# A change to a kernel

A Trainium2 kernel in raw Bass. Each change is traced through the code before it is run; then its result is given, and at the end why.

## The inputs

The reference program's inputs, by name, type and shape:

~~~text
x: float32 [128, 32, 256]
ctx_1024: float32 [128, 257, 256]
L0_xattn_wq: float32 [256, 256]
L0_xattn_wk: float32 [256, 256]
L0_xattn_wv: float32 [256, 256]
L0_attn_W_in: float32 [1024, 256]
L0_attn_b_in: float32 [1024]
L0_attn_W_gate: float32 [512, 256]
L0_attn_b_gate: float32 [512]
L0_attn_W_out: float32 [256, 512]
L0_attn_b_out: float32 [256]
L0_attn_A_log: float32 [512, 16]
L0_attn_B_mat: float32 [512, 16]
L0_attn_C_mat: float32 [512, 16]
L0_attn_D_vec: float32 [512]
L0_ffn_W_fc: float32 [1024, 256]
L0_ffn_ln_w: float32 [1024]
L0_ffn_ln_b: float32 [1024]
L0_ffn_W_proj: float32 [256, 1024]
L1_xattn_Wq: float32 [256, 256]
L1_xattn_bq: float32 [256]
L1_xattn_Wk: float32 [256, 256]
L1_xattn_bk: float32 [256]
L1_xattn_Wv: float32 [256, 256]
L1_xattn_bv: float32 [256]
L1_xattn_scale: float32 [1, 1, 256]
L1_attn_W_q: float32 [256, 256]
L1_attn_W_k: float32 [256, 256]
L1_attn_W_v: float32 [256, 256]
L1_attn_W_o: float32 [256, 256]
L1_attn_W_down_kv: float32 [256, 64]
L1_attn_W_up_k: float32 [64, 256]
L1_attn_W_up_v: float32 [64, 256]
L1_ffn_w1: float32 [1024, 256]
L1_ffn_b1: float32 [1024]
L1_ffn_w2: float32 [256, 1024]
L1_ffn_b2: float32 [256]
~~~

## The kernel

This version passes the check below. Parts that the changes do not touch are left out, as marked.

~~~python
from contextlib import ExitStack
import numpy as np
import concourse.bass as bass
from concourse import mybir
F32 = mybir.dt.float32
F32R = mybir.dt.float32r
BF16 = mybir.dt.bfloat16
ALU = mybir.AluOpType
ACT = mybir.ActivationFunctionType
AX_X = mybir.AxisListType.X
ds = bass.ds
P = 128
B = 128
T = 32
# ... lines 15 to 17 left out
GB = P // T
NG = B // GB
SG = 4
NS = NG // SG
SB = SG * GB
TS = SG * P
EI = 512
# ... lines 25 to 36 stand in the diff
HH = 8
HF = 1024
FC = HF // P
LN_EPS = 1e-5
K_EPS = 1e-6
LAG = SG
STEPS = NG + LAG + 1
RING = 6
MAGIC = 12582912.0
class Chain:
    def __init__(self, eng, sem, base=0):
        self.eng, self.sem, self.base, self.n = eng, sem, base, 0
    def __call__(self, ins):
        self.n += 1
        ins.then_inc(self.sem, 1)
        self.eng.wait_ge(self.sem, self.base + self.n)
def apart(eng):
    eng.nop(nofuse=True)
def perceiver(nc, a, out):
# ... lines 56 to 58 left out
    def sb(name, shape, dt=F32):
        return alloc(ctx, name, shape, dt)
    def sem(name):
        return ctx.enter_context(nc.semaphore(name))
    with ctx:
        x_mid = nc.dram_tensor("x_mid", (NG * P, D), F32, kind="Internal").ap()
# ... lines 65 to 73 left out
        ident = sb("ident", [P, P])
# ... lines 75 to 79 left out
        sums, tot, thr, nthr, gam = (sb(n, [P, 4]) for n in "sums tot thr nthr gam".split())
        ones = sb("ones", [P, P])
        nhalf = sb("nhalf", [P, 4])
        roots = sb("roots", [P, 8])
        s_nat = [sem(f"w2_nat{i}") for i in range(4)]
        s_abs, s_sum, s_sign, s_sign_links = (sem(n) for n in "w2_abs w2_sum w2_sign w2_sign_links".split())
# ... lines 86 to 94 left out
def loop1(nc, a, outer, alloc, g):
    stack = ExitStack()
    counted = []
    def sb(name, shape, dt=F32):
        return alloc(stack, name, shape, dt)
    def sem(name):
        s = stack.enter_context(nc.semaphore(name))
        counted.append(s)
        return s
    with stack:
# ... lines 105 to 109 left out
        w_oT = sb("w_oT", [P, CB, D])
        kbias = sb("kbias", [P, 2, D], BF16)
        ones_b = sb("ones_b", [P, P], BF16)
        epi = sb("epi", [P, D])
        bout = sb("bout", [P, D])
        cols = sb("cols", [P, 4 * CB + 2 * CB * NST])
        d_vec, b_x, b_dl, b_gh = (cols[:, k * CB:(k + 1) * CB] for k in range(4))
        a_neg = cols[:, 4 * CB:4 * CB + CB * NST].rearrange("p (c n) -> p c n", c=CB)
        w_st = cols[:, 4 * CB + CB * NST:].rearrange("p (c n) -> p c n", c=CB)
# ... lines 119 to 125 stand in the diff
        s26 = [sb(f"s26_{i}", [P, 8]) for i in range(2)]
        rat = [sb(f"rat{i}", [P, 8]) for i in range(2)]
        rk = [sb(f"rk{i}", [P, 4]) for i in range(2)]
        Gs = sb("Gs", [P, DC, GB, D])
        kvt = sb("kvt", [P, GB, DC, T])
        kse = sb("kse", [P, D])
        xcur = [sb(f"xcur{i}", [P, D]) for i in range(2)]
        xT = sb("xT", [P, DC, TS])
        qT = sb("qT", [P, DC, TS])
        bst = sb("bst", [P, 6])
        mv0, mv1 = sb("mv0", [P, 2]), sb("mv1", [P, 2])
        ve0, ve1 = sb("ve0", [P, 1]), sb("ve1", [P, 1])
        rstd0, rstd1 = sb("rstd0", [P, 1]), sb("rstd1", [P, 1])
        mx, nbias = sb("mx", [P, 1]), sb("nbias", [P, 1])
        negm, rsum, rinv = (sb(n, [P, 1]) for n in "negm rsum rinv".split())
# ... lines 141 to 148 left out
        dx = sb("dx", [P, TS])
        gate = sb("gate", [P, TS])
        abuf = [sb(f"abuf{i}", [P, 2, TS]) for i in range(2)]
        gL = [sb(f"gL{i}", [P, 2, TS]) for i in range(2)]
        gV = [gL[1], sb("gV", [P, 2, TS])]
        gP = [sb(f"gP{i}", [P, 2, TS]) for i in range(3)]
        yac = sb("yac", [P, 2, TS])
        yg = sb("yg", [P, CB, TS])
        v = {**g, **locals()}
        v["sems"] = {n: sem(n) for n in (
            "xb_ready xo_ready x0_bst x0_var x0_rstd x_bst x_var x_rstd nbias_ready lnh_ready hT_full hT_ready q_full q_ready xT_in "
# ... lines 160 to 166 stand in the diff
        prologue1(nc, a, v, sem)
        main1(nc, a, v)
        with nc.Block() as block:
            @block.gpsimd
            def _(pool):
                for s in counted:
# ... lines 173 to 181 stand in the diff
    wqT = yg[:, 2, :].rearrange("p (c n) -> p c n", c=DC)
    wkT = yg[:, 3, :].rearrange("p (c n) -> p c n", c=DC)
    ab, ey, w1, dd = (gP[0][:, k, :].rearrange("p (r n) -> p r n", r=2)[:, r, :] for k in range(2) for r in range(2))
    ln1, t5, t6, bki = (gP[1][:, k, :].rearrange("p (r n) -> p r n", r=2)[:, r, :] for k in range(2) for r in range(2))
    kl, kl2, kl3, vl = (gL[0][:, k, :].rearrange("p (r n) -> p r n", r=2)[:, r, :] for k in range(2) for r in range(2))
    hi_b, mid_b, lo_b = (gL[1][:, 0, :].bitcast(BF16).rearrange("p (r n) -> p r n", r=4)[:, r, :] for r in range(3))
    kl_n, kl_j = (gL[1][:, 1, :].rearrange("p (r n) -> p r n", r=2)[:, r, :] for r in range(2))
    left_T = qT[:, 0, 0:DC * P].rearrange("p (c n) -> p c n", c=DC)
    kst = qT[:, 1, 0:DC * P].rearrange("p (c n) -> p c n", c=DC)
# ... lines 191 to 197 stand in the diff
        def _(sp):
            sp.dma_start(wqT, a["h_wqT"]).then_inc(in_qk, 16)
            sp.dma_start(wkT, a["h_wkT"]).then_inc(in_qk, 16)
            sp.dma_start(yg[:, 0:2, 0:TS].rearrange("p c n -> p (c n)"), a["h_rows"].partition_broadcast(P)).then_inc(in_rows, 16)
            sp.dma_start(w_k[:, :, :], a["L1_xattn_Wk"].rearrange("(c p) n -> p c n", p=P)).then_inc(in_k, 16)
            sp.dma_start(wv1[:, :, :], a["L1_xattn_Wv"].rearrange("(c p) n -> p c n", p=P)).then_inc(in_k, 16)
            sp.dma_start(left_T, a["h_leftT"]).then_inc(in_k, 16)
            sp.dma_start(cols[:, :], a["h_cols"]).then_inc(in_cols, 16)
            sp.dma_start(ident[:, :], a["c_ident"]).then_inc(in_cols, 16)
            sp.dma_start(xT[:, :, :], a["h_xT"][0]).then_inc(S["xT_in"], 16)
            sp.dma_start(xcur[0][:, :], a["x"].rearrange("b t d -> (b t) d")[0:P, :]).then_inc(S["x_in"][0], 16)
            sp.dma_start(cT[0][:, :, :, :].rearrange("p b c l -> p (b c l)"), a["h_ctxT"][0]).then_inc(S["cT_in"][0], 16)
            for b in range(GB):
                sp.dma_start(left_n[0][b * T:(b + 1) * T, :], a["ctx_1024"][b, L - 1, :].partition_broadcast(T)).then_inc(S["left_in"][0], 16)
            sp.dma_start(pairmask[:, :], a["c_pairmask"]).then_inc(in_mask, 16)
            sp.dma_start(wv[:, :, :], a["L0_xattn_wv"].rearrange("(c p) n -> p c n", p=P)).then_inc(in_mask, 16)
            sp.dma_start(cx[0][:, :, :, :].rearrange("p b j d -> p b (j d)"),
                         a["ctx_1024"][0:GB, 0:2 * P, :].rearrange("b (p j) d -> p b (j d)", j=2)).then_inc(S["cx_in"][0], 16)
            sp.dma_start(w_pT[:, :, :], a["h_wpT"]).then_inc(in_w, 16)
            sp.dma_start(w_oT[:, :, :], a["h_woT"]).then_inc(in_w, 16)
            sp.wait_ge(s_act, 7)
            with nc.allow_non_contiguous_dma(reason="the left tokens' values, sixteen at a time"):
                sp.dma_start(vleft.rearrange("h b c d -> b c h d"),
# ... lines 221 to 227 stand in the diff
            pool.memset(roots[:, 4:8], -0.5).then_inc(s_set, 1)
            for i in range(2):
                pool.memset(abuf[i][:, :, :], 0.0)
            pool.wait_ge(s_set, 1)
            pool.wait_ge(s_act, 3)
            pool.tensor_tensor(kl3, kl, kl2, ALU.mult).then_inc(s_pool, 1)
# ... lines 234 to 236 left out
        def _(pe):
# ... lines 238 to 252 left out
            for c in range(DC):
                last = pe.transpose(ps_c2[:, c * P:(c + 1) * P], kl_n[:, c * P:(c + 1) * P], ident[:, :])
# ... lines 255 to 272 left out
        def _(dve):
# ... lines 274 to 301 left out
            for j in range(2):
                link(dve.tensor_scalar(kbias[:, j, :], hi_b, ident[:, 0:1], None, ALU.mult))
                for k, piece in ((1, mid_b), (2, lo_b)):
                    link(dve.scalar_tensor_tensor(out=kbias[:, j, :], in0=piece, scalar=ident[:, k:k + 1], in1=kbias[:, j, :],
# ... lines 306 to 313 left out
            link(dve.tensor_tensor(w_st, w_st, c0.unsqueeze(1).broadcast_to([P, CB, NST]), ALU.mult))
            link(dve.tensor_scalar(w_st, w_st, 0.5, None, ALU.mult))
            link(dve.tensor_scalar(d_vec, d_vec, 0.5, None, ALU.mult))
            dve.tensor_tensor(db_x[:, :], d_vec, b_x, ALU.mult)
            dve.tensor_scalar(b_gh, b_gh, 0.5, None, ALU.mult)
# ... lines 319 to 324 left out
def drain_uses():
    order = [("q", 0), ("q", 1)]
    for G in range(STEPS):
        g, sc, J = G % SG, G // SG, G - LAG
# ... lines 329 to 333 left out
            order += [("q", 2 * (sc + 1)), ("q", 2 * (sc + 1) + 1)]
    table, by_act, by_dve = {}, 0, 0
    for n, use in enumerate(order):
        table[use] = (n + 1, by_act, by_dve)
        by_act += use[0] != "wo"
        by_dve += use[0] in ("x", "wo")
# ... lines 340 to 350 stand in the diff
    ps_u, ps_m, ps_f, ps_y = v["ps_s"], v["ps_m"], v["ps_c2"], v["ps_t"]
    ps_s = ps_f
    x_mid, x_in, ctx_in = v["x_mid"], a["x"].rearrange("b t d -> (b t) d"), a["ctx_1024"]
    S = v["sems"]
    use = drain_uses()
    def filled(kind, k):
        return use[kind, k][0]
    def act_took(kind, k):
        return use[kind, k][1] + 1
    def dve_took(kind, k):
        return use[kind, k][2] + 1
    def stages(G):
        A = G if G < NG else None
        C = G - 1 if 1 <= G <= NG else None
        J = G - LAG if 0 <= G - LAG < NG else None
        Z = G - LAG - 1 if 0 <= G - LAG - 1 < NG else None
        return A, C, J, Z
    def b3(x, n):
        return x.rearrange("p (c n) -> p c n", c=n)
    def load_x(sp, G):
        if G >= 2:
            sp.wait_ge(S["xb_ready"], G - 1)
            sp.wait_ge(S["lnh_ready"], G - 1)
        sp.dma_start(xcur[G % 2][:, :], x_in[G * P:(G + 1) * P, :]).then_inc(S["x_in"][G % 2], 16)
    def load_left(sp, G):
        if G >= 2:
            sp.wait_ge(S["o_ready"], G - 1)
        for b in range(GB):
            sp.dma_start(left_n[G % 2][b * T:(b + 1) * T, :],
                         ctx_in[G * GB + b, L - 1, :].partition_broadcast(T)).then_inc(S["left_in"][G % 2], 16)
    def load_xT(sp, s):
        if s >= 1:
            sp.wait_ge(S["pj_full"], filled("q", 2 * s - 1))
        sp.dma_start(xT[:, :, :], a["h_xT"][s]).then_inc(S["xT_in"], 16)
# ... lines 385 to 393 left out
    def sync_step(sp, G):
        A, C, J, Z = stages(G)
# ... lines 396 to 410 left out
        if g == 0 and sc >= 2:
            s = sc - 2
            for h in range(2):
                sp.wait_ge(S["pj_dve"], dve_took("wo", 2 * s + h))
                sp.dma_start(x_mid[(2 * s + h) * 2 * P:(2 * s + h + 1) * 2 * P, :].rearrange("(g p) d -> p g d", p=P),
                             xb[s % 2][:, 2 * h:2 * h + 2, :]).then_inc(S["x_out"][h], 16)
    def pe_bank(pe, kind, k):
        _, by_act, by_dve = use[kind, k]
        if by_act:
            pe.wait_ge(S["pj_act"], by_act)
        if by_dve:
            pe.wait_ge(S["pj_dve"], by_dve)
    def pe_queries(pe, s, ec):
        pe.wait_ge(S["xT_in"], 16 * (s + 1))
        pe_bank(pe, "q", 2 * s + ec)
        for dc in range(DC):
            last = pe.matmul(ps_p, m_qk[:, dc, ec * P:(ec + 1) * P], xT[:, dc, :], start=(dc == 0), stop=(dc == DC - 1))
        last.then_inc(S["pj_full"], 1)
    def pe_scores(pe, G):
        pe.wait_ge(S["cT_in"][G % 2], 16 * (G // 2 + 1))
        if G % SG == 0:
            pe.wait_ge(S["pj_act"], act_took("q", 2 * (G // SG) + 1))
# ... lines 433 to 436 left out
        for dc in range(DC):
            for b in range(GB):
                t0 = (G % SG * GB + b) * T
                last = pe.matmul(ps_s[b * T:(b + 1) * T, 0:L], qT[:, dc, t0:t0 + T], cT[G % 2][:, b, dc, :],
# ... lines 441 to 453 left out
    def pe_gram(pe, G, b):
# ... lines 455 to 459 left out
        for dc in range(DC):
            for j in range(2):
                last = pe.matmul(ps_g[:, dc * D:(dc + 1) * D], cx[G % 2][:, b, j, dc * P:(dc + 1) * P],
                                 kcube[N % RING][:, j, :], start=(j == 0), stop=(j == 1))
        last.then_inc(S["g_full"], 1)
    def pe_finish(pe, G):
# ... lines 466 to 469 left out
        for half in range(2):
            for dc in range(DC):
                for r in range(4):
                    f0 = half * P + r * T
                    last = pe.matmul(fin[r * T:(r + 1) * T, :, half, :], wv1[:, dc, f0:f0 + T],
                                     Gs[:, dc, :, f0:f0 + T], start=(dc == 0), stop=(dc == DC - 1),
                                     skip_group_check=True)
        last.then_inc(S["fin_full"], 1)
    def pe_key_sums(pe, G):
# ... lines 479 to 484 left out
        for j in range(2):
            for b in range(GB):
                last = pe.matmul(ps_f[b * T:(b + 1) * T, D:2 * D], ones[:, 0:T], kcube[(G * GB + b) % RING][:, j, :],
                                 start=(j == 0), stop=(j == 1), skip_group_check=True)
        last.then_inc(S["kse_full"], 1)
    def pe_sums(pe, G):
        pe.wait_ge(S["kse_ready"], G + 1)
        pe.wait_ge(S["hT_ready"], G + 1)
        if G + 1 < NG:
            pe.wait_ge(S["x_added"], G + 2)
# ... lines 495 to 511 stand in the diff
            pe.wait_ge(v["in_w"], 32)
        if kind == "delta" and cb == 0:
            pe.wait_ge(S["hT_ready"], SG * (s + 1))
        pe_bank(pe, kind, J)
        r = {"delta": 0, "x": 4, "gate": 8}[kind] + cb
        for dc in range(DC):
            last = pe.matmul(ps_p, w_pT[:, dc, r * P:(r + 1) * P], hT[s % 2][:, dc, :], start=(dc == 0), stop=(dc == DC - 1))
        last.then_inc(S["pj_full"], 1)
    def pe_out(pe, s, h):
        if h == 0:
            pe.wait_ge(S["yg_ready"], CB * (s + 1))
        pe_bank(pe, "wo", 2 * s + h)
        for k in range(2):
            t0 = (2 * h + k) * P
            for cb in range(CB):
                last = pe.matmul(ps_p[:, k * D:(k + 1) * D], yg[:, cb, t0:t0 + P], w_oT[:, cb, :], start=(cb == 0), stop=(cb == CB - 1))
        last.then_inc(S["pj_full"], 1)
    def pe_step(pe, G):
        A, C, J, Z = stages(G)
# ... lines 531 to 534 left out
        if C is not None:
            pe.wait_ge(S["lnh_ready"], C + 1)
            if C:
                pe.wait_ge(S["ks_added"], C)
            for dc in range(DC):
                last = pe.transpose(ps_m[:, dc * P:(dc + 1) * P], lnh[:, dc * P:(dc + 1) * P], ident[:, :])
# ... lines 541 to 550 left out
        if A is not None:
# ... lines 552 to 555 left out
            for j in range(2):
                last = pe.transpose(ps_m[:, j * P:(j + 1) * P], pr[:, j * P:(j + 1) * P], ident[:, :])
# ... lines 558 to 561 left out
        if A is not None:
            pe.wait_ge(S["pT_ready"], A + 1)
            if A == 0:
                pe.wait_ge(v["in_mask"], 32)
# ... lines 566 to 571 left out
        if J is not None:
            pe_project(pe, "gate", J)
        if A is not None:
            pe_keys(pe, A, 2)
            pe.wait_ge(S["o_ready"], A + 1)
            for dc in range(DC):
                last = pe.transpose(ps_m[:, dc * P:(dc + 1) * P], o_sb[:, dc * P:(dc + 1) * P], ident[:, :])
# ... lines 579 to 586 stand in the diff
            pe.wait_ge(S["oT_ready"], A + 1)
            for dc in range(DC):
                last = pe.matmul(ps_m[:, D:2 * D], oT[:, dc, :], wv[:, dc, :], start=(dc == 0), stop=(dc == DC - 1))
            last.then_inc(S["o_full"], 1)
        if g == SG - 1 and sc < NS - 1:
            pe_queries(pe, sc + 1, 0)
        if A is not None:
            pe_keys(pe, A, 3)
        if g == 0 and sc >= 2:
            pe_out(pe, sc - 2, 1)
        if A is not None:
            pe_gram(pe, A, 0)
        if C is not None:
# ... lines 600 to 610 stand in the diff
        for i in range(2):
            if q >= 2 or J:
                act.wait_ge(S["scan_done"], NST * J + 2 * q + i - 3)
            act.activation(abuf[q % 2][:, i, :].rearrange("p (b t) -> p b t", t=T)[:, :, 1:T],
                           delta[J % 2][:, :].rearrange("p (b t) -> p b t", t=T)[:, :, 1:T], ACT.Exp,
                           scale=a_neg[:, J % CB, 2 * q + i:2 * q + i + 1]).then_inc(S["decay_ready"], 1)
    def act_weigh(act, J, q):
        t = pool_home(q)
        for i in range(2):
            act.wait_ge(S["scan_done"], NST * J + 2 * q + i + 1)
            last = act.activation(t[:, i, :], t[:, i, :], ACT.Copy, scale=w_st[:, J % CB, 2 * q + i:2 * q + i + 1])
        last.then_inc(S["scaled"], 1)
    def act_square(act, G, b, first):
        N = G * GB + b
        p, k = (2 * G + b // 2) % 2, b % 2
        if first:
# ... lines 627 to 631 left out
            for j in range(2):
                last = act.activation(ksq[:, j, :], kcube[N % RING][:, j, :], ACT.Square, accum_out=s26[p][:, 2 * k + j:2 * k + j + 1])
            last.then_inc(S["s2_ready"], 1)
        else:
# ... lines 636 to 638 left out
            for j in range(2):
                last = act.activation(junk[:, j, :], kcube[N % RING][:, j, :], ACT.Square, accum_out=s26[p][:, 4 + 2 * k + j:5 + 2 * k + j])
            last.then_inc(S["s6_ready"], 1)
    def act_normalise(act, G):
# ... lines 643 to 645 left out
        for i in range(2):
            N = G * GB + i
            t = kcube[N % RING]
            for j in range(2):
                last = act.activation(t[:, j, :], t[:, j, :], ACT.Copy, scale=rk[k % 2][:, 2 * i + j:2 * i + j + 1])
            last.then_inc(S["kn_ready"], 1)
    def act_gram(act, G, b):
# ... lines 653 to 656 left out
        act.activation(Gs[:, :, b, :], b3(ps_g, DC), ACT.Copy).then_inc(S["gs_ready"], 1)
    def act_query(act, s, ec):
        act.wait_ge(S["pj_full"], filled("q", 2 * s + ec))
        if s:
            act.wait_ge(S["s_full"], SG * s)
        act.activation(qT[:, ec, :], ps_p, ACT.Copy).then_inc(S["pj_act"], 1)
    def act_step(act, G):
        A, C, J, Z = stages(G)
# ... lines 665 to 667 left out
        if Z is not None:
            act_decay(act, Z, 7)
# ... lines 670 to 673 left out
        if J is not None:
            act.wait_ge(S["pj_full"], filled("delta", J))
            if J >= 2:
                act.wait_ge(S["decay_ready"], NST * (J - 1))
                act.wait_ge(S["pj_dve"], dve_took("x", J - 2))
            act.activation(delta[J % 2][:, :], ps_p, ACT.Relu, bias=b_dl[:, J % CB:J % CB + 1]).then_inc(S["pj_act"], 1)
        if Z is not None:
            act_weigh(act, Z, 5)
        if C is not None:
            act_gram(act, C, 1)
        if A is not None:
            act.wait_ge(S["negm_ready"], A + 1)
            if A:
                act.wait_ge(S["o_ready"], A)
                act.wait_ge(S["pT_full"], A)
            act.activation(pr[:, :], ps_s[:, 0:L], ACT.Exp, bias=negm[:, 0:1], scale=rstd0[:, 0:1],
                           accum_out=rsum[:, 0:1]).then_inc(S["p_ready"], 1)
        if J is not None:
# ... lines 692 to 699 stand in the diff
            act_square(act, A, 0, True)
        if C is not None:
            act_gram(act, C, 2)
        if J is not None:
            act_decay(act, J, 1)
        if A is not None:
            act_square(act, A, 0, False)
# ... lines 707 to 711 left out
            act_gram(act, C, 3)
        if J is not None:
            act.wait_ge(S["pj_full"], filled("gate", J))
            if J:
                act.wait_ge(S["yg_ready"], J)
            act.activation(gate[:, :], ps_p, ACT.Tanh, bias=b_gh[:, J % CB:J % CB + 1], scale=0.5).then_inc(S["pj_act"], 1)
        if A is not None:
# ... lines 719 to 724 stand in the diff
            act_normalise(act, A)
            act_square(act, A, 2, True)
        if J is not None:
            act_weigh(act, J, 2)
            act_decay(act, J, 5)
            act_weigh(act, J, 3)
        if g == SG - 1 and sc < NS - 1:
            act_query(act, sc + 1, 0)
        if A is not None:
            act_square(act, A, 2, False)
            act_gram(act, A, 0)
            act.wait_ge(S["nbias_ready"], A + 1)
            if A:
                act.wait_ge(S["hT_full"], A)
            act.activation(lnh[:, :], xcur[A % 2][:, :], ACT.Identity, bias=nbias[:, 0:1],
                           scale=rstd1[:, 0:1]).then_inc(S["lnh_ready"], 1)
        if J is not None:
            act_decay(act, J, 6)
            act_weigh(act, J, 4)
# ... lines 744 to 747 left out
    def pool_ratio(pool, G, pair):
# ... lines 749 to 751 left out
        pool.tensor_tensor(rat[p][:, :], s26[p][:, :], roots[:, :], ALU.pow).then_inc(S["rat_ready"], 1)
# ... lines 753 to 755 left out
        pool.tensor_tensor(rk[p][:, :], rat[p][:, 0:4], rat[p][:, 4:8], ALU.mult).then_inc(S["rk_ready"], 1)
    def pool_normalise(pool, G, i):
# ... lines 758 to 761 left out
        t = kcube[N % RING]
        pool.tensor_tensor(t[:, :, :], t[:, :, :], rk[1][:, 2 * i:2 * i + 2].unsqueeze(2).broadcast_to([P, 2, D]),
                           ALU.mult).then_inc(S["kp_ready"], 1)
    def pool_cube(pool, G, b):
        N = G * GB + b
        pool.wait_ge(S["s2_ready"], N + 1)
        t = kcube[N % RING]
        pool.tensor_tensor(t[:, :, :], t[:, :, :], ksq[:, :, :], ALU.mult).then_inc(S["k3_ready"], 1)
# ... lines 770 to 783 stand in the diff
        g, sc = G % SG, G // SG
        if C is not None:
            pool_ratio(pool, C, 1)
            pool_normalise(pool, C, 0)
            pool_normalise(pool, C, 1)
        if Z is not None:
            pool_add(pool, Z, 4)
        if A is not None:
            pool_cube(pool, A, 0)
        if Z is not None:
            pool_add(pool, Z, 5)
            pool_join(pool, Z)
        if A is not None:
            pool_cube(pool, A, 1)
            pool_ratio(pool, A, 0)
        if J is not None:
            pool_add(pool, J, 1)
# ... lines 801 to 807 stand in the diff
            pool_cube(pool, A, 3)
            if A + 1 < NG:
                pool_rstd0(pool, A + 1)
        if J is not None:
            pool_add(pool, J, 3)
        if A is not None:
            if sc >= 2 and g % 2 == 0:
                pool.wait_ge(S["x_out"][g // 2], 16 * (sc - 1))
            pool.tensor_tensor(xb[sc % 2][:, g, :], xcur[A % 2][:, :], bout[:, :], ALU.add).then_inc(S["xb_ready"], 1)
    def pool_rstd0(pool, G):
        pool.wait_ge(S["x0_var"], G + 1)
        if G:
            pool.wait_ge(S["p_ready"], G)
# ... lines 821 to 826 stand in the diff
        dve.bn_aggr(mv0[:, :], bst[:, :]).then_inc(S["mx_ready"], 1)
        dve.wait_ge(S["mx_ready"], 2 * G + 1)
        if G:
            dve.wait_ge(S["x0_rstd"], G)
        dve.tensor_scalar(ve0[:, :], mv0[:, 1:2], LN_EPS, None, ALU.add).then_inc(S["x0_var"], 1)
    def dve_scan(dve, J, q):
        if q in BY_DVE:
            k = BY_DVE.index(q)
            dst = gV[k]
            if J and k == 0:
# ... lines 837 to 856 stand in the diff
            dve.wait_ge(S["decay_ready"], NST * J + 2 * q + i + 1)
            dve.tensor_tensor_scan(dst[:, i, :], abuf[q % 2][:, i, :], ps_u[:, :], 0.0, ALU.mult, ALU.add).then_inc(S["scan_done"], 1)
    def dve_weigh(dve, Z, k, i):
        n = 2 * BY_DVE[k] + i
# ... lines 861 to 867 stand in the diff
            if Z >= CB:
                dve.wait_ge(S["pj_full"], filled("wo", 2 * (Z // CB - 1) + 1))
            dve.scalar_tensor_tensor(out=yg[:, Z % CB, :], in0=gV[k][:, i, :], scalar=w, in1=ps_y[:, :],
                                     op0=ALU.mult, op1=ALU.add).then_inc(S["y_read"], 1)
        else:
            dve.scalar_tensor_tensor(out=ps_y[:, :], in0=gV[k][:, i, :], scalar=w, in1=ps_y[:, :],
                                     op0=ALU.mult, op1=ALU.add).then_inc(S["y_state"], 1)
    def dve_keys(dve, G, b):
# ... lines 876 to 881 left out
        dve.tensor_tensor(kcube[N % RING][:, :, :], b3(ps_k[N % 2], 2), epi[:, :].unsqueeze(1).broadcast_to([P, 2, D]),
                          ALU.max).then_inc(S["kf_ready"], 1)
    def dve_out(dve, s, h):
        dve.wait_ge(S["pj_full"], filled("wo", 2 * s + h))
        dve.wait_ge(S["xb_ready"], SG * (s + 1))
        t = xb[s % 2][:, 2 * h:2 * h + 2, :]
        dve.tensor_tensor(t, t, b3(ps_p, 2), ALU.add).then_inc(S["pj_dve"], 1)
    def dve_step(dve, G):
        A, C, J, Z = stages(G)
        g, sc = G % SG, G // SG
        if Z is not None:
            dve_scan(dve, Z, 6)
# ... lines 894 to 902 left out
        if Z is not None:
            dve_scan(dve, Z, 7)
        if A is not None:
            dve.wait_ge(S["p_ready"], A + 1)
            dve.reciprocal(rinv[:, :], rsum[:, :]).then_inc(S["rinv_ready"], 1)
        if J is not None:
            dve.wait_ge(S["pj_full"], filled("x", J))
            dve.wait_ge(S["pj_act"], act_took("delta", J))
            if J:
# ... lines 912 to 919 stand in the diff
            if A:
                dve.wait_ge(S["pv_full"], A)
            dve.tensor_copy(pT[:, :], ps_m[:, 0:2 * P]).then_inc(S["pT_ready"], 1)
        if Z is not None:
            dve_weigh(dve, Z, 0, 0)
            dve_weigh(dve, Z, 0, 1)
            dve_weigh(dve, Z, 1, 0)
            dve_weigh(dve, Z, 1, 1)
            dve.wait_ge(S["y_read"], Z + 1)
            dve.wait_ge(S["pacc_done"], NSUM * (Z + 1))
            dve.tensor_tensor(yg[:, Z % CB, :], yg[:, Z % CB, :], yac[:, 0, :], ALU.add).then_inc(S["y_summed"], 1)
            dve.wait_ge(S["y_summed"], Z + 1)
# ... lines 932 to 937 stand in the diff
                dve.wait_ge(S["oT_full"], A)
            dve.wait_ge(S["left_in"][A % 2], 16 * GB * (A // 2 + 1))
            dve.scalar_tensor_tensor(out=o_sb[:, :], in0=left_n[A % 2][:, :], scalar=pr[:, L - 1:L], in1=ps_m[:, 0:D],
                                     op0=ALU.mult, op1=ALU.add).then_inc(S["o_ready"], 1)
        if J is not None:
            dve_scan(dve, J, 1)
# ... lines 944 to 949 left out
        if J is not None:
            dve_scan(dve, J, 2)
        if J is not None:
            dve_scan(dve, J, 3)
        if A is not None:
            dve.wait_ge(S["o_full"], A + 1)
            dve.wait_ge(S["rinv_ready"], A + 1)
            dve.scalar_tensor_tensor(out=xcur[A % 2][:, :], in0=ps_m[:, D:2 * D], scalar=rinv[:, 0:1], in1=xcur[A % 2][:, :],
                                     op0=ALU.mult, op1=ALU.add).then_inc(S["x_added"], 1)
            dve.wait_ge(S["x_added"], A + 1)
# ... lines 960 to 968 stand in the diff
            dve.tensor_copy(kse[:, :], ps_f[:, D:2 * D]).then_inc(S["kse_ready"], 1)
        if A is not None:
            dve.wait_ge(S["x_bst"], 2 * A + 2)
            dve.tensor_scalar(ve1[:, :], mv1[:, 1:2], LN_EPS, None, ALU.add).then_inc(S["x_var"], 1)
        if g == 0 and sc >= 2:
            dve_out(dve, sc - 2, 0)
        if J is not None:
            dve_scan(dve, J, 4)
        if A is not None:
            dve_keys(dve, A, 3)
        if C is not None:
            dve.wait_ge(S["kvt_ready"], C + 1)
            kv = kv_all[:, C * GB:(C + 1) * GB, :, :].rearrange("p b c e -> p (b c) e")
            kvn = kvt[:, :, :, :].rearrange("p b c e -> p (b c) e")
            dve.scalar_tensor_tensor(out=kv, in0=kvn[:, :, 0:HD], scalar=pairmask[:, 0:1],
# ... lines 984 to 995 stand in the diff
            ks = ks_all[:, C * GB:(C + 1) * GB, :]
            dve.tensor_tensor(ks, ks, sums, ALU.add).then_inc(S["ks_added"], 1)
        if J is not None:
            dve_scan(dve, J, 5)
        if C is not None:
            kv = kv_all[:, C * GB:(C + 1) * GB, :, :].rearrange("p b c e -> p (b c) e")
            kvn = kvt[:, :, :, :].rearrange("p b c e -> p (b c) e")
            dve.wait_ge(S["kv_half"], C + 1)
            dve.scalar_tensor_tensor(out=kv, in0=kvn[:, :, HD:2 * HD], scalar=pairmask[:, 1:2],
# ... lines 1005 to 1015 stand in the diff
            sp.wait_ge(v["s_left"], 16)
            for h in range(HH):
                sp.dma_start(kv_all[h * HD:(h + 1) * HD, :, :, :].rearrange("p b c d -> p (b c d)"),
                             v["vleft_dram"][h].rearrange("b c d -> (b c d)").partition_broadcast(HD)).then_inc(v["s_left"], 16)
            for G in range(STEPS):
                sync_step(sp, G)
# ... lines 1022 to 1030 left out
        def _(act):
# ... lines 1032 to 1035 left out
            for k in range(4):
# ... lines 1037 to 1039 left out
                junk2 = Gs[:, :, :, :].rearrange("p c b n -> p (c b n)")
# ... lines 1041 to 1047 left out
        def _(dve):
            dve_stats0(dve, 0)
            dve.wait_ge(v["in_mask"], 32)
            for G in range(STEPS):
                dve_step(dve, G)
                if G == 0:
                    dve.wait_ge(v["s_left"], 16 * (1 + HH))
# ... lines 1055 to 1062 stand in the diff
        return alloc(stack, name, shape, dt)
    def sem(name):
        return stack.enter_context(nc.semaphore(name))
    with stack:
        rows2 = sb("rows2", [P, 3 * D + HF])
        W = {
            "fcT": sb("fcT", [P, DC, HF], F32R),
# ... lines 1070 to 1091 left out
        v = {**g, "W": W, "sem": sem, "v_e": v_e, "nmagic": nmagic, "ln_eps": ln_eps, "rms_eps": rms_eps, "rows2": rows2}
# ... lines 1093 to 1095 left out
def prologue2(nc, a, v, sb):
    W, sem, ident = v["W"], v["sem"], v["ident"]
# ... lines 1098 to 1106 left out
    s_first, s_in, s_small, s_kv, s_crow, s_dn = (sem(f"w2_{n}") for n in "first in small kv crow dn".split())
# ... lines 1108 to 1119 left out
    with nc.Block() as block:
        @block.sync
        def _(sp):
            for dst, src in first:
                sp.dma_start(dst, src).then_inc(s_first, 16)
            for dst, src in loads:
                sp.dma_start(dst, src).then_inc(s_in, 16)
            sp.wait_ge(s_in, 16 * len(loads))
        @block.gpsimd
        def _(pool):
# ... lines 1130 to 1133 left out
            pool.tensor_copy(W["identb"][:, :], ident[:, :])
# ... lines 1135 to 1182 left out
def main2(nc, a, v, sb):
    W, ident, isp, nhalf, kv_all, ks_all, x_mid, out = (v[k] for k in "W ident isp nhalf kv_all ks_all x_mid out_flat".split())
    roots, nmagic, ln_eps, rms_eps = (v[k] for k in "roots nmagic ln_eps rms_eps".split())
    ps_c1, ps_cf, ps_d, ps_e1, ps_e2, fb = v["ps_t"], v["ps_kv"][0], v["ps_s"], v["ps_m"], v["ps_c2"], v["ps_kv"][1]
    names = ("c_in c_var c_rstd c_h c_turn c_hi c_hT c_fc c_gelu c_bn c_gr c_gn c_gturn c_gT c_proj c_xpc x3 "
# ... lines 1188 to 1192 left out
             "f_max f_i f_qs h_m h_i h_qs h_ds").split()
    S = {n: v["sem"](n) for n in names}
    x_c, x_p, x3, x3b, x4, x4b, x5, x5b, y = (sb(n, [P, D]) for n in "x_c x_p x3 x3b x4 x4b x5 x5b y".split())
    hc, hd, he = (sb(n, [P, D]) for n in "hc hd he".split())
# ... lines 1197 to 1199 left out
    hdT, qfT, heT, qTe, kTe, oTe = (sb(n, [P, DC, P]) for n in "hdT qfT heT qTe kTe oTe".split())
    kq, ksq, qcube = (sb(n, [P, D]) for n in ("kq", "ksq2", "qcube"))
# ... lines 1202 to 1219 left out
    sm = {n: sb("sm_" + n, [P, w]) for n, w in dict(
        c_bn=6, c_mv=2, c_ve=1, g_ve=1, d_ve=1, e_ve=1, f_ve=1, h_ve=1, c_r=1, g_bn=12, g_mv=2, g_r=1, d_bn=6, d_mv=2, d_r=1, s26=2, rr=2, d_is=1, e_bn=6, e_mv=2, e_r=1,
# ... lines 1222 to 1232 left out
    def pe_body(pe, s):
# ... lines 1234 to 1238 left out
        if g is not None:
            after(pe, "c_h", g)
            after(pe, "x3", g - 2)
            turn(ps_c1, hc[:, :], DC, ident[:, :]).then_inc(S["c_turn"], 1)
# ... lines 1243 to 1285 left out
        if g is not None:
            after(pe, "d_k3", g)
            turn(ps_d, qcube[:, :], DC, ident[:, :]).then_inc(S["d_qturn"], 1)
        g = s[3]
        if g is not None:
            after(pe, "e_h", g)
            turn(ps_e1, he[:, :], DC, ident[:, :]).then_inc(S["e_turn"], 1)
# ... lines 1293 to 1323 left out
        if g is not None:
            after(pe, "c_gn", g)
            for hh in range(2):
                last = turn(ps_cf[:, hh, :], gn[:, hh * 512:(hh + 1) * 512], 4, ident[:, :])
# ... lines 1328 to 1339 left out
        if g is not None:
# ... lines 1341 to 1343 left out
            turn(ps_d, hd[:, :], DC, ident[:, :]).then_inc(S["d_turn"], 1)
        g = s[4]
        if g is not None:
            after(pe, "e_o", g)
            turn(ps_e2, o_e[:, :], DC, ident[:, :]).then_inc(S["e_oturn"], 1)
# ... lines 1349 to 1365 left out
    def act_body(act, s):
# ... lines 1367 to 1377 left out
        if g is not None:
            after(act, "d_kf", g)
            act.activation(ksq[:, :], kq[:, :], ACT.Square, accum_out=sm["s26"][:, 1:2]).then_inc(S["d_s2"], 1)
# ... lines 1381 to 1386 left out
        if g is not None:
            after(act, "d_k3", g)
            act.activation(ksq[:, :], qcube[:, :], ACT.Square, accum_out=sm["s26"][:, 0:1]).then_inc(S["d_s6"], 1)
# ... lines 1390 to 1419 left out
        if g is not None:
            after(act, "f_hqd", g)
            act.activation(hqb[:, :], hq[:, :], ACT.Identity, bias=nmagic[:, 0:1]).then_inc(S["f_hq"], 1)
# ... lines 1423 to 1429 left out
        if g is not None:
            after(act, "f_qd", g)
            act.activation(fqb[:, :], fq[:, :], ACT.Identity, bias=nmagic[:, 0:1]).then_inc(S["f_q"], 1)
# ... lines 1433 to 1462 left out
    def pool_body(pool, s):
        g = s[0]
        if g is not None:
# ... lines 1466 to 1468 left out
            pool.tensor_tensor(sm["c_r"][:, :], sm["c_ve"][:, :], nhalf[:, 0:1], ALU.pow).then_inc(S["c_rstd"], 1)
# ... lines 1470 to 1492 left out
        if g is not None:
            after(pool, "d_s2", g)
            after(pool, "d_qturn", g - 1)
            pool.tensor_tensor(qcube[:, :], kq[:, :], ksq[:, :], ALU.mult).then_inc(S["d_k3"], 1)
# ... lines 1497 to 1506 left out
        if g is not None:
# ... lines 1508 to 1510 left out
            pool.tensor_tensor(sm["e_r"][:, :], sm["e_ve"][:, :], nhalf[:, 0:1], ALU.pow).then_inc(S["e_rstd"], 1)
        g = s[2]
        if g is not None:
            after(pool, "d_s6", g)
            pool.tensor_tensor(sm["rr"][:, :], sm["s26"][:, :], roots[:, 3:5], ALU.pow).then_inc(S["d_r"], 1)
# ... lines 1516 to 1526 left out
        if g is not None:
# ... lines 1528 to 1530 left out
            pool.tensor_tensor(sm["g_r"][:, :], sm["g_ve"][:, :], nhalf[:, 0:1], ALU.pow).then_inc(S["c_gr"], 1)
        g = s[6]
        if g is not None:
# ... lines 1534 to 1536 left out
            pool.tensor_tensor(sm["h_r"][:, :], sm["h_ve"][:, :], nhalf[:, 0:1], ALU.pow).then_inc(S["f_hrstd"], 1)
# ... lines 1538 to 1551 left out
        if g is not None:
            after(pool, "f_eps", g)
            pool.tensor_tensor(sm["f_r"][:, :], sm["f_ve"][:, :], nhalf[:, 0:1], ALU.pow).then_inc(S["f_rstd"], 1)
        g = s[1]
        if g is not None:
# ... lines 1557 to 1563 left out
            pool.tensor_tensor(sm["d_r"][:, :], sm["d_ve"][:, :], nhalf[:, 0:1], ALU.pow).then_inc(S["d_rstd"], 1)
# ... lines 1565 to 1802 left out
def laid_out(i):
# ... lines 1804 to 1816 left out
    c0[0:NST] = i["L0_attn_C_mat"][0]
# ... lines 1818 to 1845 left out
~~~

## The check

Each version is built for the chip and then run in the instruction-level simulator with its race detector on. The run must end, and the outputs must be finite and agree with the reference within bounds. A version can fail by a data race, a semaphore race, a deadlock, NaN or inf, wrong values, a read of memory that it has not written, or a refusal by the build. The simulator fills memory that was never written with NaN and refuses most reads of bytes that still belong to an earlier tile. The race detector takes semaphore waits and drains, with what follows from them, as order. Queue order serves between TensorE's matmuls and transposes, except in the row-tile case below; on another engine it does not order a compute instruction's write after an earlier compute instruction's read, whatever the distance. It also counts as data races, when nothing orders them, two engines on one PSUM bank and 32-partition quadrant, reads included; two matmuls from different row tiles of one tiling mode into one bank and quadrant; and two Pool instructions in which different Q7 cores both read or both write the same 16 partitions, the cores being counted from each operand's start partition. A wait on an engine's compute instruction covers its earlier compute instructions. Most reads of SBUF or PSUM bytes last written under another tensor's name are refused, padding included.

## Change 1, to the kernel above

~~~diff
--- before.py
+++ after.py
@@ -25,12 +25,10 @@
 CB = EI // P
 NST = 16
 NPAIR = NST // 2
-BY_POOL = (1, 2, 3, 4, 5)
+BY_POOL = (0, 1, 2, 3, 4, 5)
 BY_DVE = (6, 7)
-BY_PE = tuple(q for q in range(NPAIR) if q not in BY_POOL and q not in BY_DVE)
-NPE = len(BY_PE)
 NADD = len(BY_POOL)
-NSUM = NADD + 1
+NSUM = NADD
 NACC = 2 * len(BY_DVE) - 1
 H = 16
 HD = 16
@@ -119,7 +117,6 @@
         db_x = sb("db_x", [P, CB])
         left_n = [sb(f"left_n{i}", [P, D]) for i in range(2)]
         pairmask = sb("pairmask", [P, 2])
-        diag = sb("diag", [P, CB, 2 * NPE, P])
         kcube = [sb(f"kcube{i}", [P, 2, D]) for i in range(RING)]
         ksq = sb("ksq", [P, 2, D])
         junk = sb("junk", [P, 2, D], BF16)
@@ -160,7 +157,7 @@
             "s_full mx_ready negm_ready p_ready rinv_ready pT_full pT_ready pv_full o_ready oT_full oT_ready o_full x_added "
             "k_full kf_ready s2_ready k3_ready s6_ready rat_ready rk_ready kn_ready kp_ready g_full gs_ready fin_full kse_full kse_ready "
             "kst_full kvt_ready kv_half kv_added ks_added "
-            "pj_full pj_act pj_dve delta_ready dx_ready gate_ready decay_ready scaled scan_done y_full pacc_done "
+            "pj_full pj_act pj_dve delta_ready dx_ready gate_ready decay_ready scaled scan_done pacc_done "
             "y_read y_state y_summed yg_ready").split()}
         for n in ("cT_in", "cx_in", "x_in", "left_in", "x_out"):
             v["sems"][n] = [sem(f"{n}{i}") for i in range(2)]
@@ -173,9 +170,9 @@
                     pool.sem_clear(s)
 def prologue1(nc, a, v, sem):
     (ident, isp, nhalf, roots, ones, kv_all, ks_all, m_qk, wv, w_k, wv1, w_pT, w_oT, kbias, ones_b, epi, bout, cols, a_neg,
-     w_st, d_vec, b_x, b_gh, db_x, left_n, pairmask, diag, abuf, gL, gP, yg, qT) = (v[k] for k in (
+     w_st, d_vec, b_x, b_gh, db_x, left_n, pairmask, abuf, gL, gP, yg, qT) = (v[k] for k in (
         "ident isp nhalf roots ones kv_all ks_all m_qk wv w_k wv1 w_pT w_oT kbias ones_b epi bout cols a_neg "
-        "w_st d_vec b_x b_gh db_x left_n pairmask diag abuf gL gP yg qT").split())
+        "w_st d_vec b_x b_gh db_x left_n pairmask abuf gL gP yg qT").split())
     ps_t, ps_c2, ps_s, ps_m, vleft = v["ps_t"], v["ps_c2"], v["ps_s"], v["ps_m"], v["vleft_dram"]
     rows = yg[:, 0:2, :].rearrange("p c (r n) -> p (c r) n", n=D)
     bk, scale, c0 = rows[:, 0, :], rows[:, 1, :], rows[:, 2, 0:NST]
@@ -191,7 +188,7 @@
     qsum, ls, lr = (qT[:, 1, DC * P + 4 * k:DC * P + 4 * k + 4] for k in range(3))
     in_rows, in_qk, in_k, in_cols, in_mask, in_w = (sem(f"pro_{n}") for n in "rows qk k cols mask w".split())
     s_set, s_act, s_dve, s_own, s_pe, s_pool, s_left = (sem(f"pro_{n}") for n in "set act dve own pe pool left".split())
-    v["in_mask"], v["in_w"], v["s_left"], v["s_diag"] = in_mask, in_w, s_left, sem("pro_diag")
+    v["in_mask"], v["in_w"], v["s_left"] = in_mask, in_w, s_left
     S, cT, cx, xT, xcur = (v[k] for k in "sems cT cx xT xcur".split())
     with nc.Block() as block:
         @block.sync
@@ -221,7 +218,8 @@
                              vl.rearrange("p (c h d) -> p c h d", c=DC, h=HH)).then_inc(s_left, 16)
         @block.gpsimd
         def _(pool):
-            pool.memset(nhalf[:, :], -0.5)
+            pool.memset(nhalf[:, 0:1], -0.5)
+            pool.memset(nhalf[:, 1:2], -1.0)
             pool.memset(ones[:, :], 1.0)
             pool.memset(ones_b[:, :], 1.0)
             pool.memset(roots[:, 0:4], 0.5)
@@ -340,11 +338,11 @@
     return table
 def main1(nc, a, v):
     (ident, ones, nhalf, roots, kv_all, ks_all, cx, cT, m_qk, wv, w_k, wv1, w_pT, w_oT, kbias, ones_b, epi, bout, a_neg, w_st, d_vec,
-     b_x, b_dl, b_gh, db_x, left_n, pairmask, diag, kcube, ksq, junk, s26, rat, rk, Gs, kvt, kse, xcur, xT, qT, bst, mv0, mv1,
+     b_x, b_dl, b_gh, db_x, left_n, pairmask, kcube, ksq, junk, s26, rat, rk, Gs, kvt, kse, xcur, xT, qT, bst, mv0, mv1,
      ve0, ve1, rstd0, rstd1, nbias, mx, negm, rsum, rinv, pr, pT, o_sb, oT, lnh, xb, hT, delta, dx, gate, abuf, gL, gV, gP, yac, yg) = (
         v[k] for k in (
             "ident ones nhalf roots kv_all ks_all cx cT m_qk wv w_k wv1 w_pT w_oT kbias ones_b epi bout a_neg w_st d_vec "
-            "b_x b_dl b_gh db_x left_n pairmask diag kcube ksq junk s26 rat rk Gs kvt kse xcur xT qT bst mv0 mv1 "
+            "b_x b_dl b_gh db_x left_n pairmask kcube ksq junk s26 rat rk Gs kvt kse xcur xT qT bst mv0 mv1 "
             "ve0 ve1 rstd0 rstd1 nbias mx negm rsum rinv pr pT o_sb oT lnh xb hT delta dx gate abuf gL gV gP yac yg").split())
     ps_k = [v["ps_kv"][0][:, i, :] for i in range(2)]
     ps_g, ps_p = (v["ps_kv"][1][:, i, :] for i in range(2))
@@ -495,17 +493,6 @@
         for c in range(DC):
             last = pe.transpose(ps_m[:, c * P:(c + 1) * P], kse[:, c * P:(c + 1) * P], ident[:, :])
         last.then_inc(S["kst_full"], 1)
-    def pe_states(pe, J, q):
-        k = BY_PE.index(q)
-        if k == 0 and J == 0:
-            pe.wait_ge(v["s_diag"], CB * 2 * NPE)
-        pe.wait_ge(S["scan_done"], NST * J + 2 * q + 2)
-        if k == 0 and J:
-            pe.wait_ge(S["y_read"], J)
-        for i in range(2):
-            last = pe.matmul(ps_y[:, :], diag[:, J % CB, 2 * k + i, :], pe_home(J, q)[:, i, :], start=(k == 0 and i == 0),
-                             stop=(k == NPE - 1 and i == 1))
-        last.then_inc(S["y_full"], 1)
     def pe_project(pe, kind, J):
         s, cb = divmod(J, CB)
         if kind == "delta" and J == 0:
@@ -579,8 +566,6 @@
             last.then_inc(S["oT_full"], 1)
         if C is not None:
             pe_finish(pe, C)
-        if J is not None:
-            pe_states(pe, J, 0)
         if g == 0 and sc >= 2:
             pe_out(pe, sc - 2, 0)
         if A is not None:
@@ -600,11 +585,10 @@
             pe_sums(pe, C)
         if g == SG - 1 and sc < NS - 1:
             pe_queries(pe, sc + 1, 1)
-    def pe_home(J, q):
-        return gL[0]
+    gP = gP + [gL[0]]
     def pool_home(q):
         k = BY_POOL.index(q)
-        return yac if k == 0 else gP[(k - 1) % 3]
+        return yac if k == 0 else gP[(k - 1) % 4]
     def act_decay(act, J, q):
         if q == 0:
             act.wait_ge(S["pj_act"], act_took("delta", J))
@@ -692,8 +676,8 @@
             act.wait_ge(S["pj_full"], filled("x", J))
             act.wait_ge(S["pj_dve"], dve_took("x", J))
             if J:
-                act.wait_ge(S["pacc_done"], NSUM * (J - 1) + 1)
-            act.activation(dx[:, :], ps_p, ACT.Identity, bias=db_x[:, J % CB:J % CB + 1],
+                act.wait_ge(S["y_read"], J)
+            act.activation(ps_y[:, :], ps_p, ACT.Identity, bias=db_x[:, J % CB:J % CB + 1],
                            scale=d_vec[:, J % CB:J % CB + 1]).then_inc(S["pj_act"], 1)
             act_decay(act, J, 0)
         if A is not None:
@@ -719,6 +703,7 @@
             act_square(act, A, 1, False)
         if J is not None:
             act_decay(act, J, 3)
+            act_weigh(act, J, 0)
             act_weigh(act, J, 1)
             act_decay(act, J, 4)
         if A is not None:
@@ -770,14 +755,11 @@
     def pool_add(pool, J, q):
         k = BY_POOL.index(q)
         pool.wait_ge(S["scaled"], NADD * J + k + 1)
-        if k == 0:
-            pool.wait_ge(S["pj_act"], act_took("x", J))
-            pool.tensor_tensor(yac[:, 0, :], yac[:, 0, :], dx[:, :], ALU.add).then_inc(S["pacc_done"], 1)
-        else:
-            pool.wait_ge(S["pacc_done"], NSUM * J + k)
-            pool.tensor_tensor(yac[:, :, :], yac[:, :, :], pool_home(q)[:, :, :], ALU.add).then_inc(S["pacc_done"], 1)
+        if k > 1:
+            pool.wait_ge(S["pacc_done"], NSUM * J + k - 1)
+        pool.tensor_tensor(yac[:, :, :], yac[:, :, :], pool_home(q)[:, :, :], ALU.add).then_inc(S["pacc_done"], 1)
     def pool_join(pool, J):
-        pool.wait_ge(S["pacc_done"], NSUM * J + NADD)
+        pool.wait_ge(S["pacc_done"], NSUM * J + NADD - 1)
         pool.tensor_tensor(yac[:, 0, :], yac[:, 0, :], yac[:, 1, :], ALU.add).then_inc(S["pacc_done"], 1)
     def pool_step(pool, G):
         A, C, J, Z = stages(G)
@@ -801,7 +783,12 @@
         if A is not None:
             pool_cube(pool, A, 2)
             pool.wait_ge(S["x_var"], A + 1)
+            if A:
+                pool.wait_ge(S["lnh_ready"], A)
+            pool.tensor_tensor(nbias[:, :], mv1[:, 0:1], nhalf[:, 1:2], ALU.mult).then_inc(S["x_rstd"], 1)
             pool.tensor_tensor(rstd1[:, :], ve1[:, :], nhalf[:, 0:1], ALU.pow).then_inc(S["x_rstd"], 1)
+            pool.wait_ge(S["x_rstd"], 2 * A + 2)
+            pool.tensor_tensor(nbias[:, :], nbias[:, :], rstd1[:, :], ALU.mult).then_inc(S["nbias_ready"], 1)
         if J is not None:
             pool_add(pool, J, 2)
         if A is not None:
@@ -821,6 +808,8 @@
         pool.tensor_tensor(rstd0[:, :], ve0[:, :], nhalf[:, 0:1], ALU.pow).then_inc(S["x0_rstd"], 1)
     def dve_stats0(dve, G):
         dve.wait_ge(S["x_in"][G % 2], 16 * (G // 2 + 1))
+        if G:
+            dve.wait_ge(S["x_bst"], 2 * G)
         dve.bn_stats(bst[:, :], xcur[G % 2][:, :]).then_inc(S["x0_bst"], 1)
         dve.wait_ge(S["x0_bst"], G + 1)
         apart(dve)
@@ -837,20 +826,15 @@
                 dve.wait_ge(S["y_state"], NACC * (J - 1) + 2)
             elif J:
                 dve.wait_ge(S["y_read"], J)
-        elif q in BY_PE:
-            k = BY_PE.index(q)
-            dst = pe_home(J, q)
-            if J:
-                dve.wait_ge(S["y_full"], J)
         else:
             k = BY_POOL.index(q)
             dst = pool_home(q)
             if k == 0 and J:
                 dve.wait_ge(S["y_summed"], J)
-            elif k >= 4:
-                dve.wait_ge(S["pacc_done"], NSUM * J + k - 2)
+            elif k >= 5:
+                dve.wait_ge(S["pacc_done"], NSUM * J + k - 4)
             elif k and J:
-                dve.wait_ge(S["pacc_done"], NSUM * (J - 1) + (k + 4 if k + 3 < NADD else k + 1))
+                dve.wait_ge(S["pacc_done"], NSUM * (J - 1) + (k + 4 if k + 4 < NADD else k))
         if q == 0:
             dve.wait_ge(S["pj_dve"], dve_took("x", J))
         for i in range(2):
@@ -861,7 +845,7 @@
         w = w_st[:, Z % CB, n:n + 1]
         dve.wait_ge(S["scan_done"], NST * Z + n + 1)
         if k == 0 and i == 0:
-            dve.wait_ge(S["y_full"], NPE * (Z + 1))
+            dve.wait_ge(S["pj_act"], act_took("x", Z))
         else:
             dve.wait_ge(S["y_state"], NACC * Z + 2 * k + i)
         if k == 1 and i == 1:
@@ -912,8 +896,6 @@
                 dve.wait_ge(S["scan_done"], NST * J)
             dve.scalar_tensor_tensor(out=ps_u[:, :], in0=ps_p, scalar=b_x[:, J % CB:J % CB + 1], in1=delta[J % 2][:, :], op0=ALU.add,
                                      op1=ALU.mult).then_inc(S["pj_dve"], 1)
-        if J is not None:
-            dve_scan(dve, J, 0)
         if A is not None:
             dve_keys(dve, A, 1)
             dve.wait_ge(S["pT_full"], A + 1)
@@ -932,6 +914,8 @@
             dve.wait_ge(S["pj_act"], act_took("gate", Z))
             dve.scalar_tensor_tensor(out=yg[:, Z % CB, :], in0=gate[:, :], scalar=1.0, in1=yg[:, Z % CB, :], op0=ALU.add,
                                      op1=ALU.mult).then_inc(S["yg_ready"], 1)
+        if J is not None:
+            dve_scan(dve, J, 0)
         if A is not None:
             dve.wait_ge(S["pv_full"], A + 1)
             if A:
@@ -960,9 +944,13 @@
             dve.bn_stats(bst[:, :], xcur[A % 2][:, :]).then_inc(S["x_bst"], 1)
             dve.wait_ge(S["x_bst"], 2 * A + 1)
             apart(dve)
+            if A:
+                dve.wait_ge(S["nbias_ready"], A)
             dve.bn_aggr(mv1[:, :], bst[:, :]).then_inc(S["x_bst"], 1)
         if C is not None:
             dve.wait_ge(S["fin_full"], C + 1)
+            if C:
+                dve.wait_ge(S["kv_added"], C)
             dve.transpose(kvt[:, :, :, :].rearrange("p b c e -> p (b c e)"), ps_f[:, 0:D]).then_inc(S["kvt_ready"], 1)
             if C:
                 dve.wait_ge(S["kst_full"], C)
@@ -984,12 +972,6 @@
                                      in1=kv, op0=ALU.mult, op1=ALU.add).then_inc(S["kv_half"], 1)
         if g == 0 and sc >= 2:
             dve_out(dve, sc - 2, 1)
-        if A is not None:
-            dve.wait_ge(S["x_rstd"], A + 1)
-            if A:
-                dve.wait_ge(S["lnh_ready"], A)
-            dve.scalar_tensor_tensor(out=nbias[:, :], in0=mv1[:, 0:1], scalar=-1.0, in1=rstd1[:, :], op0=ALU.mult,
-                                     op1=ALU.mult).then_inc(S["nbias_ready"], 1)
         if C is not None:
             dve.wait_ge(S["kst_full"], C + 1)
             sums = ps_m[:, 0:D].rearrange("p (c b k) -> p b c k", c=DC, b=GB)[:, :, :, 0]
@@ -1005,11 +987,6 @@
                                      in1=kv, op0=ALU.mult, op1=ALU.add).then_inc(S["kv_added"], 1)
         if A is not None and A + 1 < NG:
             dve_stats0(dve, A + 1)
-    def dve_diagonals(dve):
-        for cb in range(CB):
-            for i in range(2 * NPE):
-                n = 2 * BY_PE[i // 2] + i % 2
-                dve.tensor_scalar(diag[:, cb, i, :], ident[:, :], w_st[:, cb, n:n + 1], None, ALU.mult).then_inc(v["s_diag"], 1)
     with nc.Block() as block:
         @block.sync
         def _(sp):
@@ -1055,8 +1032,6 @@
                     dve.tensor_tensor(kv_all[:, :, :, :], kv_all[:, :, :, :],
                                       ks_all[:, :, :].unsqueeze(3).broadcast_to([P, B, DC, HD]), ALU.mult).then_inc(v["s_left"], 16)
                     dve.wait_ge(v["s_left"], 16 * (2 + HH))
-                if G == 2:
-                    dve_diagonals(dve)
 def loop2(nc, a, outer, alloc, g):
     stack = ExitStack()
     def sb(name, shape, dt=F32):
~~~

### Trace

**Step 1. Hunks in order.**
- Constants: BY_POOL gains 0, so NADD=6 and NSUM=6; BY_PE and NPE go.
- `diag`, `y_full` and `s_diag` go.
- `nhalf` gets column 0 = -0.5 and column 1 = -1.0; columns 2 and 3 are unset.
- `pe_states` and its call go. `pe_home` goes, and `gP` gains `gL[0]` as a fourth slot.
- ACT writes the d·x term into `ps_y`, waiting on `y_read`. `act_weigh(J, 0)` is new.
- `pool_add`, `pool_join` and the slot waits of `dve_scan` are renumbered.
- nbias moves to Pool; `x_rstd` now rises by 2 per group.
- DVE gains waits before `bn_stats`, `bn_aggr(mv1)` and the `kvt` transpose. `dve_weigh` waits on `pj_act`. `dve_scan(J, 0)` moves behind the yg block.
- The diagonals go.

**Step 2. Names.** Is any removed name still used? `y_full`, `pe_home`, `diag`, `s_diag` and `NPE` have no other printed use. `gP = gP + [gL[0]]` stands at the level of `main1`, where `gP` is already a local, so the closures see four slots. `prologue1` takes the three-slot list and uses indices 0 and 1. This closes.

**Step 3. nhalf.** Does anything read columns 2 and 3, or column 1 as -0.5? Every printed pow takes `nhalf[:, 0:1]`; wider pow operands come from `roots`. Pool lines 234-236 of the prologue and several others are left out. Nothing printed reads a bad column.

**Step 4. pacc_done counts.** `pool_add` is called for q=1,2,3 under J and q=4,5 under Z, never for q=0. Now k=q. Add 1 waits `scaled >= 6J+2`, which covers weigh 0 and weigh 1, and it makes pacc 6J+1. Add 2 waits 6J+1 and makes 6J+2, and so on until add 5 makes 6J+5. The join waits 6J+5 and makes 6J+6 = NSUM*(J+1), the value DVE awaits before it reads `yac`. The weigh order on ACT is 0,1,2,3,4, then 5 in the next step, so `scaled` matches. For J=0 the values are 1..6; for J=31 they are 187..192.

**Step 5. Slots.** The homes are k=1 gP0, k=2 gP1, k=3 gP2, k=4 gL0, k=5 gP0. Scan 5 waits 6J+5-4 = 6J+1, which is add 1, the reader of gP0. Scan 1 with J>0: k+4=5 < 6, so it waits 6(J-1)+5, which is add 5. For k=2 the test 6<6 fails and the wait is 6(J-1)+2, its own add; k=3 and k=4 likewise. Each wait names the slot's last reader. ACT's in-place scaling precedes that add through `scaled`.

Could gL0 clash with the prologue's `vl` DMA? DVE waits `s_left` for 16*(1+HH) at G=0, long before the first scan at G=4.

**Step 6. yac.** Scan (J,0) overwrites both halves. The last readers of J-1 are Pool's join and DVE's yg add. DVE has waited `pacc_done` 6J and `y_summed` J. The move behind the yg block is necessary: at its old place `y_summed` J would come from a later instruction of the same queue. The new order removes that self-wait.

**Step 7. ps_y.** ACT writes it from `ps_p`; both are fp32 and in different banks. Its WAR wait is `y_read >= J`, incremented by `dve_weigh(Z,1,1)`, the last reader, with Z=J-1. DVE reads after `pj_act >= act_took("x", Z)`, which that very activation increments. Later weighs chain on `y_state` 3Z+1, 3Z+2, 3Z+3. PE no longer touches the bank in the main loop. No two engines can meet there.

**Step 8. Does ACT's new wait close a cycle?** In step G, ACT stops at `y_read` J. DVE must pass scans (Z,6) and (Z,7), the reciprocal, the x drain, `dve_keys(A,1)` and `pT_full` A+1, then four weighs. decay(Z,7) and exp come before that activation on ACT. Of ACT's instructions the x drain waits only for the delta drain, also earlier on ACT.

`pT_full` needs PE to transpose `pr`, which stands before the gate projection that awaits `pj_act` of x. A `pe_gram(C,3)` before that transpose would need `act_gram(C,2)`, which is behind the stop; PE's lines 541-550, 552-555, 558-561 and 566-571 are left out, so its place is not visible. The y_read weigh itself does not wait on Pool. For Z>=4 it waits on "wo" 1, filled at G=8, while Z=4 is at G=9; "wo" 3 is filled at G=12 and needed at G=13. No printed cycle.

**Step 9. And the moved scan?** DVE waits `pacc_done` 6J before scan (J,0). The join stands behind `pool_cube(A,0)`, which needs `s2_ready` from `act_square(A,0,True)`. On ACT that follows dx and decay (J,0), whose wait is scan_done 16J-3 and 16J-2, already met by the previous channel's scans. decay (J,1) needs at most 16J. decay (J,2) needs 16J+1, but the square precedes it. weigh (Z,5), needed by add 5, precedes exp. The queue moves on.

Scan (J,5) waits for add 1, behind `pool_ratio(A,0)`; that depends on squares of blocks 0 and 1, placed before weigh (J,1). Scans 1 to 4 already precede scan 5 on DVE. No cycle.

**Step 10. nbias.** Pool waits `x_var` A+1 (mv1 and ve1 ready) and `lnh_ready` A (ACT has read old nbias and rstd1). The mult and the pow make 2A+2, and the last mult waits for exactly that. Pool has no PSUM operand here, all operands are [P,1] fp32 from partition 0, and each core keeps its own partitions. The value is -mean*rstd, as before.

ACT waits `nbias_ready` A+1, which follows the pow, so rstd1 is covered. DVE rewrites mv1 only after `nbias_ready` A, and ve1 after it too. Could Pool and ACT block each other? `lnh_ready` A belongs to the former step's ACT work, which needs `nbias_ready` A only.

**Step 11. Order lost with removed DVE waits.** `bst` in `dve_stats0(G)` is rewritten after `bn_aggr(mv1)` read it; `x_bst >= 2G` closes it, two increments per group. `kvt` is rewritten after the kv_added read; `kv_added >= C` closes it. `kse` has `kst_full`. `xcur` reuse goes through `lnh_ready` in `load_x`, which follows nbias, x_var and `x_bst`. `gate` keeps `yg_ready`. `ps_m` sums keep `kst_full`, and PE keeps `ks_added`. rinv is protected by the `x_added` wait. For mv0, the ve0 read precedes x0_var, rstd0 and p_ready, which DVE waits on. ACT's former wait on Pool's pacc is replaced by one on DVE; the printed homes are still covered through scan_done.

**Step 12. Edges.** In step 36, of A, C, J and Z, only Z=31 runs, with scans 6 and 7, add 4, add 5, join and weighs among its work. `act_took("x",31)` is met. Space only shrinks by `diag`. Arithmetic: q=0 goes through ACT scaling and Pool adds instead of the PE, and d·x enters once, in ps_y.

**Step 13. Weighing.** No printed line gives a fault. The riskiest new access is ACT's write of `ps_y`, closed by `act.wait_ge(S["y_read"], J)` and read behind `pj_act`. What remains is the unseen place of `pe_gram(C,3)` and unseen uses of `nhalf`. The forecast is a pass.

Verdict before the run: it passes the check (chance of passing: 80 in 100).

### Result

The version passed the check.

## Why change 1 passed

A near version deadlocked:

~~~text
DeadlockException: Deadlock detected!
simulate(): machine quiescent with 23 timeline(s) still parked — deadlock:
  Core 0: DVE waits for an instruction of its own.
  The program has branches, so an instruction said to be still to come may never run.
  Core 0: DVE is stuck at I-11328 (EventSemaphore, just before kernel.py:840): y_summed (Sem167) is 0 and must be >= 1. DVE I-11353 (TensorTensor, kernel.py:912) would add 1, but comes 16 instructions after this wait, on the same engine; 31 more instructions would add to it.
[cut]
~~~

From that version to this one:

~~~diff
--- before.py
+++ after.py
@@ -809,4 +809,6 @@
     def dve_stats0(dve, G):
         dve.wait_ge(S["x_in"][G % 2], 16 * (G // 2 + 1))
+        if G:
+            dve.wait_ge(S["x_bst"], 2 * G)
         dve.bn_stats(bst[:, :], xcur[G % 2][:, :]).then_inc(S["x0_bst"], 1)
         dve.wait_ge(S["x0_bst"], G + 1)
@@ -895,6 +897,4 @@
             dve.scalar_tensor_tensor(out=ps_u[:, :], in0=ps_p, scalar=b_x[:, J % CB:J % CB + 1], in1=delta[J % 2][:, :], op0=ALU.add,
                                      op1=ALU.mult).then_inc(S["pj_dve"], 1)
-        if J is not None:
-            dve_scan(dve, J, 0)
         if A is not None:
             dve_keys(dve, A, 1)
@@ -915,4 +915,6 @@
             dve.scalar_tensor_tensor(out=yg[:, Z % CB, :], in0=gate[:, :], scalar=1.0, in1=yg[:, Z % CB, :], op0=ALU.add,
                                      op1=ALU.mult).then_inc(S["yg_ready"], 1)
+        if J is not None:
+            dve_scan(dve, J, 0)
         if A is not None:
             dve.wait_ge(S["pv_full"], A + 1)
@@ -948,4 +950,6 @@
         if C is not None:
             dve.wait_ge(S["fin_full"], C + 1)
+            if C:
+                dve.wait_ge(S["kv_added"], C)
             dve.transpose(kvt[:, :, :, :].rearrange("p b c e -> p (b c e)"), ps_f[:, 0:D]).then_inc(S["kvt_ready"], 1)
             if C:
~~~

The place most easily broken is the first write of `yac` for a channel. With q=0 now in `BY_POOL`, `dve_scan(dve, J, 0)` writes `yac` and waits `y_summed >= J`. That count is raised by DVE's own `yg` add for Z, and in one step Z = J-1, so the add that supplies count J belongs to the same DVE step.

The near version issued the scan before that block. Its message shows the self-wait: DVE parked on `y_summed`, 0 where 1 is needed, with the TensorTensor that would add 1 sixteen instructions later on the same engine. An engine queue runs in order, so the wait can never be met. That is J=1 with Z=0.

In this version the call `dve_scan(dve, J, 0)` stands after the `yg_ready` instruction, so the add precedes the wait. In the kernel before the change q=0 went to `gL[0]` and waited on `y_full`, which PE raised, so the early place was harmless.

The deciding rule comes from the code's order and the message. The other two moved-in waits (`x_bst`, `kv_added`) guard rewrites of `bst` and `kvt`.

On a chip. No chip run of this version is shown, and a pass in the simulator leaves that open.

The trace in hindsight. The forecast was right. Step 6 decided it: it names the self-wait that the near version hit.

Step 9 is true where it says "Scans 1 to 4 already precede scan 5 on DVE", but it leaves out the wait of scan 1: pacc 6(J-1)+5, add 5 of the former channel, which Pool runs under Z in the same step. That wait adds nothing, because DVE has already waited for pacc 6J in the yg block before scan (J,0).

Step 10 is false where it says that `lnh_ready` A "needs `nbias_ready` A only": behind the first group that activation also waits for `hT_full`. The pass shows no deadlock from it.

Step 5's "Each wait names the slot's last reader" holds as recounted: 6J+1 for k=5, 6(J-1)+5 for k=1, 6(J-1)+2, +3, +4 for the rest.

Steps 3 and 8 rested on left-out lines. The pass settles their doubts, the unseen place of `pe_gram` and unseen `nhalf` uses, in the simulator.

To carry over. When work moves from one home or engine to another and its slot wait changes to a different semaphore, find the instruction that raises the awaited count and check that it does not stand later on the waiting engine's own queue.
